# GRU edge phase (B5): destination index tiles for the row gather deepened from four slots to eight, with the scalar engine copying indices six groups ahead

A Trainium2 kernel in raw Bass, reviewed for correctness before it was run.

## The reference

~~~python
import numpy as np
import jax
import jax.numpy as jnp
def _softmax(x, axis=-1):
    return jax.nn.softmax(x, axis=axis)
def _gelu(x):
    return jax.nn.gelu(x, approximate=True)
def _silu(x):
    return jax.nn.silu(x)
def _sigmoid(x):
    return jax.nn.sigmoid(x)
def _layernorm(x, axis=-1, eps=1e-05):
    m = jnp.mean(x, axis=axis, keepdims=True)
    v = jnp.var(x, axis=axis, keepdims=True)
    return (x - m) / jnp.sqrt(v + eps)
def _scatter_add(tgt, idx, src, axis=0):
    return tgt.at[idx].add(src)
def _segment_sum(src, seg, n):
    return jax.ops.segment_sum(src, seg, n)
kernel_name = 'mk_gnn_preln_d4_gnn_r64_c1bc0d'
def setup_inputs(seed: int=0):
    np.random.seed(seed)
    _w = jnp.asarray
    def _rec_inputs():
        import jax
        import jax.numpy as jnp
        _gk = jax.random.key(seed)
        x = -0.000202 + 1 * jax.random.normal(jax.random.fold_in(_gk, 1), (100000, 128), jnp.float32)
        src = jax.random.randint(jax.random.fold_in(_gk, 2), (25000,), 0, 100000, jnp.int32)
        dst = jnp.minimum((100000 * jax.random.uniform(jax.random.fold_in(_gk, 3), (25000,)) ** 2.0).astype(jnp.int32), 99999)
        _o = jnp.argsort(dst, stable=True)
        src = src[_o]
        dst = dst[_o]
        edge_attr_128 = -8.16379e-05 + 0.999858 * jax.random.normal(jax.random.fold_in(_gk, 12), (25000, 128), jnp.float32)
        edge_type_9 = jax.random.randint(jax.random.fold_in(_gk, 14), (25000,), 0, 9, jnp.int32)
        return (x, src, dst, edge_attr_128, edge_type_9)
    x, src, dst, edge_attr_128, edge_type_9 = _rec_inputs()
    def _L0_gnn_setup():
        import jax, jax.numpy as jnp
        import numpy as np
        N_NODES = 50000
        N_EDGES = 25000
        D_IN = 128
        D_HID = 128
        D_OUT = 128
        def _sage_mean(h, src, dst, inv_deg, W_neigh, W_self, b_self):
            neigh_sum = jax.ops.segment_sum(h[src], dst, num_segments=h.shape[0])
            h_neigh = neigh_sum * inv_deg
            return h @ W_self.T + b_self + h_neigh @ W_neigh.T
        key = jax.random.key(seed)
        ks = jax.random.split(key, 12)
        s = 0.05
        return {'x': jax.random.normal(ks[0], (N_NODES, D_IN), jnp.float32), 'src': jax.random.randint(ks[1], (N_EDGES,), 0, N_NODES), 'dst': jax.random.randint(ks[2], (N_EDGES,), 0, N_NODES), 'W_neigh1': jax.random.normal(ks[3], (D_HID, D_IN), jnp.float32) * s, 'W_self1': jax.random.normal(ks[4], (D_HID, D_IN), jnp.float32) * s, 'b_self1': jnp.zeros((D_HID,), jnp.float32), 'W_neigh2': jax.random.normal(ks[5], (D_HID, D_HID), jnp.float32) * s, 'W_self2': jax.random.normal(ks[6], (D_HID, D_HID), jnp.float32) * s, 'b_self2': jnp.zeros((D_HID,), jnp.float32), 'W_neigh3': jax.random.normal(ks[7], (D_OUT, D_HID), jnp.float32) * s, 'W_self3': jax.random.normal(ks[8], (D_OUT, D_HID), jnp.float32) * s, 'b_self3': jnp.zeros((D_OUT,), jnp.float32)}
    _L0_gnn_all = _L0_gnn_setup()
    _L0_gnn_in = {k: v for k, v in _L0_gnn_all.items() if k in ('W_neigh1', 'W_self1', 'b_self1', 'W_neigh2', 'W_self2', 'b_self2', 'W_neigh3', 'W_self3', 'b_self3')}
    del _L0_gnn_all
    def _L1_gnn_setup():
        import jax, jax.numpy as jnp
        import numpy as np
        N, E, DIN, DOUT = (100000, 12500, 128, 128)
        BN_EPS = 1e-05
        def _mean_agg(msg, seg_ids, n):
            summed = jax.ops.segment_sum(msg, seg_ids, num_segments=n)
            cnt = jax.ops.segment_sum(jnp.ones((msg.shape[0],), msg.dtype), seg_ids, num_segments=n)
            return summed / jnp.maximum(cnt, 1.0)[:, None]
        key = jax.random.key(seed)
        ks = jax.random.split(key, 10)
        node_embs = jax.random.normal(ks[0], (N, DIN), jnp.float32)
        edge_embs = jax.random.normal(ks[1], (E, DIN), jnp.float32)
        src = jax.random.randint(ks[2], (E,), 0, N, jnp.int32)
        dst = jax.random.randint(ks[3], (E,), 0, N, jnp.int32)
        s = 1.0 / np.sqrt(DIN)
        W_O = jax.random.uniform(ks[4], (DOUT, DIN), jnp.float32, -s, s)
        b_O = jax.random.uniform(ks[5], (DOUT,), jnp.float32, -s, s)
        W_I = jax.random.uniform(ks[6], (DOUT, DIN), jnp.float32, -s, s)
        b_I = jax.random.uniform(ks[7], (DOUT,), jnp.float32, -s, s)
        W_S = jax.random.uniform(ks[8], (DOUT, DIN), jnp.float32, -s, s)
        b_S = jax.random.uniform(ks[9], (DOUT,), jnp.float32, -s, s)
        gamma = jnp.ones((DOUT,), jnp.float32)
        beta = jnp.zeros((DOUT,), jnp.float32)
        return dict(node_embs=node_embs, edge_embs=edge_embs, src=src, dst=dst, W_O=W_O, b_O=b_O, W_I=W_I, b_I=b_I, W_S=W_S, b_S=b_S, gamma=gamma, beta=beta)
    _L1_gnn_all = _L1_gnn_setup()
    _L1_gnn_in = {k: v for k, v in _L1_gnn_all.items() if k in ('W_O', 'b_O', 'W_I', 'b_I', 'W_S', 'b_S', 'gamma', 'beta')}
    del _L1_gnn_all
    def _L2_gnn_setup():
        import jax, jax.numpy as jnp
        import numpy as np
        NUM_EDGE_TYPES = 8
        HIDDEN = 128
        N_NODES = 50000
        N_EDGES = 9375
        def _gru_cell(x, h, W_ih, W_hh, b_ih, b_hh):
            H = h.shape[-1]
            gi = x @ W_ih.T + b_ih
            gh = h @ W_hh.T + b_hh
            i_r, i_z, i_n = (gi[:, :H], gi[:, H:2 * H], gi[:, 2 * H:])
            h_r, h_z, h_n = (gh[:, :H], gh[:, H:2 * H], gh[:, 2 * H:])
            r = jax.nn.sigmoid(i_r + h_r)
            z = jax.nn.sigmoid(i_z + h_z)
            n = jnp.tanh(i_n + r * h_n)
            return (1.0 - z) * n + z * h
        key = jax.random.key(seed)
        ks = jax.random.split(key, 10)
        H = HIDDEN
        h = jax.random.normal(ks[0], (N_NODES, H), dtype=jnp.float32)
        edge_index = jax.random.randint(ks[1], (2, N_EDGES), 0, N_NODES, dtype=jnp.int32)
        edge_type = jax.random.randint(ks[2], (N_EDGES,), 0, NUM_EDGE_TYPES + 1, dtype=jnp.int32)
        s = 1.0 / np.sqrt(H)
        W_msg = jax.random.uniform(ks[3], (H, H), jnp.float32, -s, s)
        b_msg = jax.random.uniform(ks[4], (H,), jnp.float32, -s, s)
        edge_embed = jax.random.normal(ks[5], (NUM_EDGE_TYPES + 1, H), dtype=jnp.float32)
        W_ih = jax.random.uniform(ks[6], (3 * H, H), jnp.float32, -s, s)
        W_hh = jax.random.uniform(ks[7], (3 * H, H), jnp.float32, -s, s)
        b_ih = jax.random.uniform(ks[8], (3 * H,), jnp.float32, -s, s)
        b_hh = jax.random.uniform(ks[9], (3 * H,), jnp.float32, -s, s)
        return {'h': h, 'edge_index': edge_index, 'edge_type': edge_type, 'num_nodes': N_NODES, 'W_msg': W_msg, 'b_msg': b_msg, 'edge_embed': edge_embed, 'W_ih': W_ih, 'W_hh': W_hh, 'b_ih': b_ih, 'b_hh': b_hh}
    _L2_gnn_all = _L2_gnn_setup()
    _L2_gnn_in = {k: v for k, v in _L2_gnn_all.items() if k in ('W_msg', 'b_msg', 'edge_embed', 'W_ih', 'W_hh', 'b_ih', 'b_hh')}
    del _L2_gnn_all
    def _L3_gnn_setup():
        import jax, jax.numpy as jnp
        import numpy as np
        N = 100000
        E = 25000
        D = 128
        key = jax.random.key(seed)
        k1, k2, k3, k4 = jax.random.split(key, 4)
        features = jax.random.normal(k1, (N, D), dtype=jnp.float32)
        W = jax.random.normal(k2, (D, D), dtype=jnp.float32) / np.sqrt(D).astype(np.float32)
        b = jax.random.normal(k3, (D,), dtype=jnp.float32) * 0.01
        edge_index = jax.random.randint(k4, (2, E), 0, N, dtype=jnp.int64)
        return {'features': features, 'W': W, 'b': b, 'edge_index': edge_index}
    _L3_gnn_all = _L3_gnn_setup()
    _L3_gnn_in = {k: v for k, v in _L3_gnn_all.items() if k in ('W', 'b')}
    del _L3_gnn_all
    return {'x': x, 'src': src, 'dst': dst, 'edge_attr_128': edge_attr_128, 'edge_type_9': edge_type_9, 'L0_gnn_W_neigh1': _L0_gnn_in['W_neigh1'], 'L0_gnn_W_self1': _L0_gnn_in['W_self1'], 'L0_gnn_b_self1': _L0_gnn_in['b_self1'], 'L0_gnn_W_neigh2': _L0_gnn_in['W_neigh2'], 'L0_gnn_W_self2': _L0_gnn_in['W_self2'], 'L0_gnn_b_self2': _L0_gnn_in['b_self2'], 'L0_gnn_W_neigh3': _L0_gnn_in['W_neigh3'], 'L0_gnn_W_self3': _L0_gnn_in['W_self3'], 'L0_gnn_b_self3': _L0_gnn_in['b_self3'], 'L1_gnn_W_O': _L1_gnn_in['W_O'], 'L1_gnn_b_O': _L1_gnn_in['b_O'], 'L1_gnn_W_I': _L1_gnn_in['W_I'], 'L1_gnn_b_I': _L1_gnn_in['b_I'], 'L1_gnn_W_S': _L1_gnn_in['W_S'], 'L1_gnn_b_S': _L1_gnn_in['b_S'], 'L1_gnn_gamma': _L1_gnn_in['gamma'], 'L1_gnn_beta': _L1_gnn_in['beta'], 'L2_gnn_W_msg': _L2_gnn_in['W_msg'], 'L2_gnn_b_msg': _L2_gnn_in['b_msg'], 'L2_gnn_edge_embed': _L2_gnn_in['edge_embed'], 'L2_gnn_W_ih': _L2_gnn_in['W_ih'], 'L2_gnn_W_hh': _L2_gnn_in['W_hh'], 'L2_gnn_b_ih': _L2_gnn_in['b_ih'], 'L2_gnn_b_hh': _L2_gnn_in['b_hh'], 'L3_gnn_W': _L3_gnn_in['W'], 'L3_gnn_b': _L3_gnn_in['b']}
def reference(x, src, dst, edge_attr_128, edge_type_9, L0_gnn_W_neigh1, L0_gnn_W_self1, L0_gnn_b_self1, L0_gnn_W_neigh2, L0_gnn_W_self2, L0_gnn_b_self2, L0_gnn_W_neigh3, L0_gnn_W_self3, L0_gnn_b_self3, L1_gnn_W_O, L1_gnn_b_O, L1_gnn_W_I, L1_gnn_b_I, L1_gnn_W_S, L1_gnn_b_S, L1_gnn_gamma, L1_gnn_beta, L2_gnn_W_msg, L2_gnn_b_msg, L2_gnn_edge_embed, L2_gnn_W_ih, L2_gnn_W_hh, L2_gnn_b_ih, L2_gnn_b_hh, L3_gnn_W, L3_gnn_b):
    import jax
    import jax.numpy as jnp
    def _L0_gnn_ref(x, src, dst, W_neigh1, W_self1, b_self1, W_neigh2, W_self2, b_self2, W_neigh3, W_self3, b_self3):
        import jax, jax.numpy as jnp
        import numpy as np
        N_NODES = 50000
        N_EDGES = 25000
        D_IN = 128
        D_HID = 128
        D_OUT = 128
        def _sage_mean(h, src, dst, inv_deg, W_neigh, W_self, b_self):
            neigh_sum = jax.ops.segment_sum(h[src], dst, num_segments=h.shape[0])
            h_neigh = neigh_sum * inv_deg
            return h @ W_self.T + b_self + h_neigh @ W_neigh.T
        n = x.shape[0]
        deg = jax.ops.segment_sum(jnp.ones((src.shape[0],), x.dtype), dst, num_segments=n)
        inv_deg = (1.0 / jnp.maximum(deg, 1.0))[:, None]
        h = jax.nn.relu(_sage_mean(x, src, dst, inv_deg, W_neigh1, W_self1, b_self1))
        h = jax.nn.relu(_sage_mean(h, src, dst, inv_deg, W_neigh2, W_self2, b_self2))
        h = _sage_mean(h, src, dst, inv_deg, W_neigh3, W_self3, b_self3)
        return h
    def _L1_gnn_ref(node_embs, edge_embs, src, dst, W_O, b_O, W_I, b_I, W_S, b_S, gamma, beta):
        import jax, jax.numpy as jnp
        import numpy as np
        N, E, DIN, DOUT = (100000, 12500, 128, 128)
        BN_EPS = 1e-05
        def _mean_agg(msg, seg_ids, n):
            summed = jax.ops.segment_sum(msg, seg_ids, num_segments=n)
            cnt = jax.ops.segment_sum(jnp.ones((msg.shape[0],), msg.dtype), seg_ids, num_segments=n)
            return summed / jnp.maximum(cnt, 1.0)[:, None]
        n = node_embs.shape[0]
        ho = _mean_agg(node_embs[src] - edge_embs, dst, n)
        hi = _mean_agg(node_embs[dst] - edge_embs, src, n)
        h = (ho @ W_O.T + b_O + hi @ W_I.T + b_I + node_embs @ W_S.T + b_S) / 3.0
        mu = jnp.mean(h, axis=0)
        var = jnp.mean(jnp.square(h - mu), axis=0)
        return (h - mu) / jnp.sqrt(var + BN_EPS) * gamma + beta
    def _L2_gnn_ref(h, edge_index, edge_type, num_nodes, W_msg, b_msg, edge_embed, W_ih, W_hh, b_ih, b_hh):
        import jax, jax.numpy as jnp
        import numpy as np
        NUM_EDGE_TYPES = 8
        HIDDEN = 128
        N_NODES = 50000
        N_EDGES = 9375
        def _gru_cell(x, h, W_ih, W_hh, b_ih, b_hh):
            H = h.shape[-1]
            gi = x @ W_ih.T + b_ih
            gh = h @ W_hh.T + b_hh
            i_r, i_z, i_n = (gi[:, :H], gi[:, H:2 * H], gi[:, 2 * H:])
            h_r, h_z, h_n = (gh[:, :H], gh[:, H:2 * H], gh[:, 2 * H:])
            r = jax.nn.sigmoid(i_r + h_r)
            z = jax.nn.sigmoid(i_z + h_z)
            n = jnp.tanh(i_n + r * h_n)
            return (1.0 - z) * n + z * h
        src = edge_index[0]
        dst = edge_index[1]
        src_h = h[src] @ W_msg.T + b_msg
        emb = edge_embed[jnp.clip(edge_type, 0, NUM_EDGE_TYPES)]
        msg = src_h + emb
        messages = jax.ops.segment_sum(msg, dst, num_segments=num_nodes)
        h_new = _gru_cell(messages, h[:num_nodes], W_ih, W_hh, b_ih, b_hh)
        result = jnp.zeros_like(h).at[:num_nodes].set(h_new)
        return result
    def _L3_gnn_ref(features, W, b, edge_index):
        import jax, jax.numpy as jnp
        import numpy as np
        N = 100000
        E = 25000
        D = 128
        n = features.shape[0]
        h = features @ W.T + b
        src, dst = (edge_index[0], edge_index[1])
        msgs = jnp.take(h, dst, axis=0)
        agg = jax.ops.segment_sum(msgs, src, num_segments=n)
        deg = jax.ops.segment_sum(jnp.ones((src.shape[0],), h.dtype), src, num_segments=n)
        return jnp.where(deg[:, None] > 0, agg / deg[:, None], jnp.zeros_like(agg))
    edge_index = jnp.stack([src, dst])
    h = jnp.maximum(_layernorm(x, axis=-1), 0.0)
    x = x + _L0_gnn_ref(h, src, dst, L0_gnn_W_neigh1, L0_gnn_W_self1, L0_gnn_b_self1, L0_gnn_W_neigh2, L0_gnn_W_self2, L0_gnn_b_self2, L0_gnn_W_neigh3, L0_gnn_W_self3, L0_gnn_b_self3)
    h = jnp.maximum(_layernorm(x, axis=-1), 0.0)
    x = x + _L1_gnn_ref(h, edge_attr_128, src, dst, L1_gnn_W_O, L1_gnn_b_O, L1_gnn_W_I, L1_gnn_b_I, L1_gnn_W_S, L1_gnn_b_S, L1_gnn_gamma, L1_gnn_beta)
    h = jnp.maximum(_layernorm(x, axis=-1), 0.0)
    x = x + _L2_gnn_ref(h, edge_index, edge_type_9, 100000, L2_gnn_W_msg, L2_gnn_b_msg, L2_gnn_edge_embed, L2_gnn_W_ih, L2_gnn_W_hh, L2_gnn_b_ih, L2_gnn_b_hh)
    h = jnp.maximum(_layernorm(x, axis=-1), 0.0)
    x = x + _L3_gnn_ref(h, L3_gnn_W, L3_gnn_b, edge_index)
    return x
_drawn_inputs = setup_inputs
def setup_inputs(seed=0):
    import zlib
    import numpy as np
    out = dict(_drawn_inputs(seed))
    spreads = {'L0_gnn_b_self1': (0.0, 0.505),
     'L0_gnn_b_self2': (0.0, 0.1),
     'L0_gnn_b_self3': (0.0, 0.1),
     'L1_gnn_gamma': (1.0, 0.2),
     'L1_gnn_beta': (0.0, 0.1)}
    factors = {'L1_gnn_b_O': 64.0,
     'L1_gnn_b_I': 64.0,
     'L1_gnn_b_S': 64.0,
     'L2_gnn_b_msg': 8.0,
     'L2_gnn_b_ih': 3.559,
     'L2_gnn_b_hh': 6.217,
     'L3_gnn_b': 21.45}
    for name, (base, spread) in spreads.items():
        noise = np.random.default_rng([zlib.crc32(name.encode()), seed]).standard_normal(out[name].shape)
        drawn = base * np.exp(spread * noise) if base else spread * noise
        out[name] = jnp.asarray(drawn.astype(out[name].dtype))
    for name, factor in factors.items():
        out[name] = (out[name] * factor).astype(out[name].dtype)
    return out
~~~

## The kernel before

This version passed the check below.

Parts that the change does not touch are left out, as marked.

~~~python
from contextlib import ExitStack
import concourse.bass as bass
from concourse import mybir
F32 = mybir.dt.float32
BF16 = mybir.dt.bfloat16
F16 = mybir.dt.float16
I32 = mybir.dt.int32
ALU = mybir.AluOpType
ACT = mybir.ActivationFunctionType
AX = mybir.AxisListType
D = 128
TILE = 4
ROWS = TILE * 128
EP = 125
EG = TILE * EP
LN_EPS = 1e-5
TYPES = 9
CHUNKS = 4
def sweep(eng, first, n, last, body, unroll=4, back=3, ahead=3, special=1):
    together(eng, [(first, n, last, special, body)], unroll, back, ahead)
def together(eng, parts, unroll=4, back=3, ahead=3):
    start = unroll * -(-(back + 1) // unroll)
# ... lines 23 to 38 left out
class Net:
    def __init__(self, nc, ctx, N, E):
        self.nc, self.ctx, self.N, self.E = nc, ctx, N, E
    def sb(self, name, shape, dt=F32):
        return self.ctx.enter_context(self.nc.sbuf_tensor(name, shape, dt))
    def sem(self, name):
        return self.ctx.enter_context(self.nc.semaphore(name))
# ... lines 46 to 71 left out
def load_weights(nc, m, a):
# ... lines 73 to 102 left out
    b3rest = [early.enter_context(nc.sbuf_tensor(f"b3_rest{k}", [128, D], F32)) for k in range(2)]
    b3piece = [early.enter_context(nc.sbuf_tensor(f"b3_piece{k}", [128, D], BF16)) for k in range(3)]
    raw = early.enter_context(nc.sbuf_tensor("weights_raw", [128, len(mats), D], F32))
    bmsg = early.enter_context(nc.sbuf_tensor("bmsg_rows", [TYPES, D], F32))
    rest = [early.enter_context(nc.sbuf_tensor(f"embed_rest{k}", [TYPES, D], F32)) for k in range(3)]
    piece = [early.enter_context(nc.sbuf_tensor(f"embed_part{k}", [TYPES, D], BF16)) for k in range(3)]
    ids = early.enter_context(nc.sbuf_tensor("ids", [TYPES, 1], F32))
# ... lines 110 to 166 left out
class Phase:
    def __init__(self, m, name):
        self.m, self.name, self.stack, self.used, self.padded = m, name, ExitStack(), [], []
    def sb(self, name, shape, dt=F32):
        return self.stack.enter_context(self.m.nc.sbuf_tensor(f"{self.name}_{name}", shape, dt))
    def slots(self, name, shape, dt=F32, count=4):
        return [self.sb(f"{name}_{k}", shape, dt) for k in range(count)]
    def sem(self, name):
        self.used.append(self.m.nc.alloc_semaphore(f"{self.name}_{name}"))
        return self.used[-1]
    def sems(self, name, count=4):
        return [self.sem(f"{name}_{k}") for k in range(count)]
    def __enter__(self):
# ... lines 180 to 199 left out
def edge_slots(P, *names):
    whole = [P.slots(name, [128, TILE, D]) for name in names]
    P.padded += [t[96:128] for w in whole for t in w]
    return [x for w in whole for x in (w, [t[0:EP] for t in w])]
def gathered(P, *names, width=D, count=4):
    whole = [P.slots(name, [128, TILE, width], count=count) for name in names]
    return [x for w in whole for x in (w, [t[0:EP] for t in w])]
# ... lines 207 to 220 left out
class DenseFirst:
    def __init__(self, nc, m, a, P, first_group, n):
        N = m.N
# ... lines 224 to 248 left out
        FIRST, START, LAST = -4, -2, n + 3
        def base_of(g):
            return min((first_group + g) * ROWS, N - ROWS) if isinstance(g, int) else (first_group + g) * ROWS
        def sync(sp):
            def body(i, u, has):
                if has(i + 4):
                    if has(i):
                        sp.wait_ge(s_n1, i + 1)
                    sp.dma_start(x[u][:], x_dram[bass.ds(base_of(i + 4), ROWS), :].rearrange("(p j) f -> p j f", j=TILE)).then_inc(s_x[u], 16)
                if has(i + 1):
                    v = (u + 1) % 4
# ... lines 260 to 273 left out
        def vector(dve):
            def body(i, u, has):
                p, q = u % 2, (u + 1) % 2
                if has(i + 2):
                    w = (u + 2) % 4
                    dve.wait_ge(s_x[w], slot_value(i + 2, w))
                    for j in range(TILE):
                        last = nc.vector.bn_stats(st[p][:, 4 + j, :], x[w][:, j, :])
# ... lines 282 to 441 left out
def order_edges(nc, m, a):
    E = m.E
    T = E // EP
    n = T // TILE
    SPAN = E // EP
    PIECE = E // 5
    COPIES = 10
    tables = {k: nc.dram_tensor("sorted_" + k, [E, 1], I32, kind="Internal").ap() for k in ("dst", "src", "edge_type_9")}
    m.edge = {k: t.rearrange("e o -> (e o)") for k, t in tables.items()}
    m.edge["ea"] = nc.dram_tensor("sorted_edge_attr", [E + 128 - EP, D], F32, kind="Internal").ap()
    m.ea_copied = 16 * (COPIES + 1)
    m.s_ea = m.nc.alloc_semaphore("edge_attr_copied")
# ... lines 454 to 561 left out
def edges_setup(nc, m, a):
    N, E = m.N, m.E
    T = E // EP
    TC = T // 2
    LOW = 256
    NH = -(-N // (2 * LOW)) * 2
    BIG = float(1 << 22)
# ... lines 569 to 584 left out
    m.VT = nc.dram_tensor("values", [T * 128, D], F32, kind="Internal").ap()
    m.XD = nc.dram_tensor("x_of_dst", [T * 128, D], F32, kind="Internal").ap()
    m.H1 = nc.dram_tensor("h1_of_dst", [T * 128, D], F32, kind="Internal").ap()
    m.LT = nc.dram_tensor("leaving_values", [T * 128, D], F32, kind="Internal").ap()
    m.TB1 = nc.dram_tensor("layer1_rows", [2 * T * 128, D], F32, kind="Internal").ap()
    m.TB2 = nc.dram_tensor("layer2_rows", [2 * T * 128, D], F32, kind="Internal").ap()
    m.HDa = nc.dram_tensor("hidden_a", [T // TILE * 128, EG], F32, kind="Internal").ap()
    m.HDb = nc.dram_tensor("hidden_b", [T // TILE * 128, EG], F32, kind="Internal").ap()
    m.KD = nc.dram_tensor("keys_dst", [T, EP], F32, kind="Internal").ap()
    m.KS = nc.dram_tensor("keys_src", [T, EP], F32, kind="Internal").ap()
    m.KT = nc.dram_tensor("keys_type", [T, EP], F32, kind="Internal").ap()
    gathers, scatters = (m.i_src, m.i_dst, m.i_src2, m.i_tb), (m.i_dstf, m.i_srcf)
    NODES = nc.dram_tensor("degree_and_position", [LOW * NH, 2], F32, kind="Internal").ap()
    keep = ExitStack()
    def sb(name, shape, dt=F32):
        return keep.enter_context(nc.sbuf_tensor("es_" + name, shape, dt))
# ... lines 601 to 634 left out
    V_MASKS = 30
    ccr = [sb(f"ccr{c}", [TC, EP]) for c in range(2)]
    c_pos = [sb(f"c_pos{k}", [128, TILE]) for k in range(4)]
    with nc.Block() as block:
# ... lines 639 to 676 left out
        def _(dve):
# ... lines 678 to 726 left out
            nc.vector.tensor_copy(m.i_src[0:EP], csrc[:]).then_inc(s_v, 1)
            nc.vector.tensor_copy(m.i_dst[0:EP], cdst[:]).then_inc(s_v, 1)
            nc.vector.tensor_scalar(t1[:], cnf[:], BIG, None, ALU.mult).then_inc(s_v, 1)
            dve.wait_ge(s_v, 48)
# ... lines 731 to 737 left out
            nc.vector.scalar_tensor_tensor(i_row[0:EP], lo_f[:], float(NH), hi_f[:], ALU.mult, ALU.add).then_inc(s_v, 1)
            nc.vector.tensor_scalar(dhi_i[:], m.i_dst[0:EP], 8, None, ALU.logical_shift_right).then_inc(s_v, 1)
            nc.vector.tensor_scalar(dlo_i[:], m.i_dst[0:EP], LOW - 1, None, ALU.bitwise_and).then_inc(s_v, 1)
            dve.wait_ge(s_v, 56)
            nc.vector.tensor_copy(dhi_f[:], dhi_i[:]).then_inc(s_v, 1)
# ... lines 743 to 866 left out
def scalar_index(nc, index, idx, s_idx, g, w):
    nc.scalar.activation(idx[w % 4][:], index[:, bass.ds(g * TILE, TILE)], ACT.Copy).then_inc(s_idx, 1)
def next_index(nc, f, index, idx, s_idx, g, w, landed):
    if f.has(g):
        f.landed(landed, g - 4, w % 4, 64)
        copy_index(nc, index, idx, s_idx, g, w)
def gather(pool, f, idx, s_idx, i, u, table, rows, landed):
    f.after(s_idx, i)
    for c in range(TILE):
# ... lines 876 to 895 left out
def share_segments(nc, m, name):
    TC, T = m.TC, m.T
    with Phase(m, name) as P:
        HL = P.sb("first_last", [128, 2, T])
        X = [[P.sb(f"rows{k}{c}", [TC, D]) for c in range(2)] for k in range(2)]
        R = [P.sb(f"shared{k}", [T // TILE, TILE * D]) for k in range(2)]
        s_hl, s_t, s_x, s_m, s_r, s_out = (P.sem(k) for k in ("hl", "turned", "rows", "summed", "shared", "out"))
        with nc.Block() as block:
            @block.vector
            def _(dve):
                nc.vector.tensor_copy(HL[:].rearrange("p k t -> p t k"), m.bank[7][:, 0:2 * T].rearrange("p (t k) -> p t k", k=2))\
                  .then_inc(s_hl, 1)
                for k in range(2):
                    for c in range(2):
                        dve.wait_ge(s_t, 2 * k + c + 1)
                        nc.vector.tensor_copy(X[k][c][:], m.bank[2 * k + c][0:TC, 0:D]).then_inc(s_x, 1)
                for k in range(2):
                    dve.wait_ge(s_m, k + 1)
                    nc.vector.tensor_copy(R[k][:], m.bank[4 + k][0:T // TILE, :]).then_inc(s_r, 1)
            @block.tensor
            def _(pe):
                pe.wait_ge(s_hl, 1)
                for k in range(2):
                    for c in range(2):
                        nc.tensor.transpose(m.bank[2 * k + c][0:TC, 0:D], HL[:, k, c * TC:(c + 1) * TC], m.ident[:]).then_inc(s_t, 1)
                pe.wait_ge(s_x, 4)
                for k, masks in ((0, m.M1), (1, m.M2)):
                    for q in range(TILE):
# ... lines 924 to 970 left out
def edges_start(nc, m, a):
    n, E = m.T // TILE, m.E
    with Phase(m, "A") as P:
# ... lines 974 to 990 left out
        with nc.Block() as block:
# ... lines 992 to 1073 left out
            def _(act):
                def body(i, u, has):
# ... lines 1076 to 1089 left out
                    if has(i - 2):
# ... lines 1091 to 1094 left out
                        f.after(s_m1, i - 6)
                        nc.scalar.activation(hsT[v][:], bS[:, 0:EG], ACT.Copy).then_inc(s_hsT, 1)
                    if has(i - 3):
                        v = (u - 3) % 4
# ... lines 1099 to 1169 left out
def layer(nc, m, k, H_in, H_out, table):
    n = m.T // TILE
    with Phase(m, f"B{k}") as P:
# ... lines 1173 to 1178 left out
        with nc.Block() as block:
# ... lines 1180 to 1210 left out
            def _(act):
                def body(i, u, has):
                    f = Flow(act, has)
                    if has(i):
                        f.after(s_agg, i)
                        f.after(s_m, i - 4)
                        nc.scalar.activation(agg[u][:], m.bank[u % 2][:, 0:EG], ACT.Copy).then_inc(s_ac, 1)
                    if has(i - 1):
                        v = (u - 1) % 4
# ... lines 1220 to 1229 left out
            def _(pe):
                def body(i, u, has):
# ... lines 1232 to 1235 left out
                    if has(i - 1):
# ... lines 1237 to 1240 left out
                        nc.tensor.matmul(m.bank[2 + v % 2][:, 0:EG], m.w[f"self{k}"], h[v][:], start=True, stop=False)
                        nc.tensor.matmul(m.bank[2 + v % 2][:, 0:EG], m.w[f"neigh{k}"], agg[v][:], start=False, stop=True).then_inc(s_m, 1)
                    if has(i - 2):
                        v = (u - 2) % 4
# ... lines 1245 to 1282 left out
def third_layer(nc, m, a):
    n = m.T // TILE
    with Phase(m, "B3") as P:
# ... lines 1286 to 1293 left out
        with nc.Block() as block:
            @block.sync
            def _(sp):
# ... lines 1297 to 1300 left out
                def body(i, u, has):
# ... lines 1302 to 1304 left out
                    if has(i + 1):
                        w = (u + 1) % 4
                        Flow(sp, has, m).after(s_x1, i - 3)
                        sp.dma_start(xd_whole[w][:], edge_rows(m.XD, i + 1)).then_inc(s_x[w], 16)
                    if has(i - 3):
                        v = (u - 3) % 4
# ... lines 1311 to 1336 left out
            def _(act):
                def body(i, u, has):
                    f = Flow(act, has)
                    if has(i):
                        f.after(s_agg, i)
                        f.after(s_m, i - 4)
                        nc.scalar.activation(agg[u][:], m.bank[u % 2][:, 0:EG], ACT.Copy).then_inc(s_ac, 1)
                    if has(i - 2):
                        ln.root(f, i - 2, (u - 2) % 4)
# ... lines 1346 to 1450 left out
def outgoing_self(nc, m, a):
    n = m.T // TILE
    with Phase(m, "B4") as P:
# ... lines 1454 to 1462 left out
        with nc.Block() as block:
            @block.sync
            def _(sp):
                def body(i, u, has):
# ... lines 1467 to 1470 left out
                    Flow(sp, has, m).landed(s_sc, i - 4, u, 64)
                    sp.dma_start(xg_whole[u][:, :, 0:D], edge_rows(m.X1, i)).then_inc(s_x[u], 16)
                sweep(sp, 0, n, n - 1, body, back=4, ahead=0, special=0)
            @block.gpsimd
# ... lines 1475 to 1484 left out
            def _(dve):
                def body(i, u, has):
                    f = Flow(dve, has)
                    if has(i - 1):
                        v = (u - 1) % 4
                        f.after(s_agg, i - 1)
                        f.after(s_m, i - 5)
                        nc.vector.tensor_copy(agg[v][:], m.bank[v % 2][:, 0:EG]).then_inc(s_ac, 1)
                    if has(i + 1):
                        selectors(nc, m, f, i + 1, (u + 1) % 4, krow, S, s_k, s_sel, s_agg)
# ... lines 1495 to 1497 left out
            def _(act):
                def body(i, u, has):
                    f = Flow(act, has)
                    if has(i):
                        f.after(s_T, i)
                        f.after(s_m, i - 2)
                        nc.scalar.activation(hT[u % 2][:], m.bank[4 + u % 2][:, 0:EG], ACT.Copy).then_inc(s_hT, 1)
                    if has(i - 1):
                        v = (u - 1) % 4
# ... lines 1507 to 1509 left out
                        nc.scalar.activation(xg_whole[v][0:EP, :, D:2 * D], m.bank[2 + v % 2][0:EP, :].rearrange("p (c f) -> p c f", c=TILE),
                                             ACT.Copy, scale=1.0 / 3.0).then_inc(s_g, 1)
                pads_clear(P, act)
                sweep(act, 0, n, n, body, back=5, ahead=0, special=0)
# ... lines 1514 to 1536 left out
HALF = TILE // 2
BLOCK = HALF * EP
# ... lines 1539 to 1565 left out
def add_incoming(nc, m, load, table, weight):
    n = m.T // TILE
    with Phase(m, "H") as P:
# ... lines 1569 to 1585 left out
        with nc.Block() as block:
# ... lines 1587 to 1597 left out
            def _(dve):
# ... lines 1599 to 1607 left out
                def body(i, u, has):
# ... lines 1609 to 1646 left out
                    if has(i):
                        f.wait(s_ix, 3 * i + 3)
                        nc.vector.tensor_scalar(idx[u][0:EP], row[u][:], 1.0, None, ALU.add).then_inc(s_i, 1)
                for t in idx:
                    nc.vector.memset(t[96:128], 1 << 22).then_inc(s_pad, 1)
# ... lines 1652 to 1656 left out
            def _(pe):
                def count(f, i, u, k):
                    v, ready = ((u, s_next) if k else (u, s_back))
                    before = (u - 1) % 4 if k == 0 else u
# ... lines 1661 to 1700 left out
            def _(act):
                def body(i, u, has):
                    f = Flow(act, has)
                    if has(i):
                        f.after(s_m, i)
                        f.after(s_w, i - 4)
                        nc.scalar.activation(sumT[u][:], m.bank[u % 2][:, 0:EG], ACT.Copy, scale=1.0 / 3.0).then_inc(s_sT, 1)
                    if has(i - 1):
                        v = (u - 1) % 4
# ... lines 1710 to 1724 left out
def add_leaving(nc, m, load, table):
    n = m.T // TILE
    with Phase(m, "O2") as P:
# ... lines 1728 to 1735 left out
        with nc.Block() as block:
# ... lines 1737 to 1773 left out
            def _(act):
                def body(i, u, has):
# ... lines 1776 to 1778 left out
                    scalar_index(nc, m.i_srcf, idx, s_i, i, u)
                    nc.scalar.activation(out[u][:], m.bank[2 + u % 2][0:EP, :].rearrange("p (c f) -> p c f", c=TILE), ACT.Copy).then_inc(s_o, 1)
                pads_clear(P, act)
                sweep(act, 0, n, n - 1, body, back=4, ahead=0, special=0)
# ... lines 1783 to 1791 left out
def batch_norm(nc, m, a):
    N = m.N
# ... lines 1794 to 1855 left out
def messages(nc, m, a):
    n = m.T // TILE
    with Phase(m, "G4") as P:
# ... lines 1859 to 1869 left out
        with nc.Block() as block:
# ... lines 1871 to 1910 left out
            def _(act):
                def body(i, u, has):
                    f = Flow(act, has)
                    if has(i):
                        ln.root(f, i, u)
                        if has(i + 4):
                            scalar_index(nc, m.i_src, idx, s_i, i + 4, u)
                    if has(i - 1):
                        v = (u - 1) % 4
# ... lines 1920 to 1922 left out
                    if has(i - 2):
                        v = (u - 2) % 4
                        f.after(s_T, i - 2)
                        f.after(s_m, i - 6)
                        nc.scalar.activation(hT[v][:], m.bank[v % 2][:, 0:EG], ACT.Copy).then_inc(s_hT, 1)
                    if has(i - 3):
                        v = (u - 3) % 4
                        f.after(s_m, i - 3)
                        f.landed(s_vo, i - 7, v)
                        f.after(s_hl, i - 7)
                        nc.scalar.activation(V[v][:], m.bank[2 + v % 2][0:EP, :].rearrange("p (c f) -> p c f", c=TILE), ACT.Copy).then_inc(s_v, 1)
                    if has(i - 4):
                        Flow(act, has, m).after(s_v, i - 4)
                        act.dma_start(value_tiles(m, i - 4), V_whole[u][:]).then_inc(s_vo[u], 16)
                pads_clear(P, act)
                for g in range(4):
                    scalar_index(nc, m.i_src, idx, s_i, g, g)
                sweep(act, 0, n, n + 3, body, back=7, ahead=4, special=0)
            @block.tensor
# ... lines 1942 to 1949 left out
                            last = nc.tensor.transpose(m.bank[v % 2][:, c * EP:(c + 1) * EP], h[v][:, c, :], m.ident[0:EP, 0:EP])
                        last.then_inc(s_T, 1)
                    if has(i - 3):
                        v = (u - 3) % 4
                        f.after(s_hT, i - 3)
                        f.after(s_one, i - 3)
                        f.after(s_v, i - 5)
                        parts = [(slice(c * EP, (c + 1) * EP), m.bank[2 + v % 2][0:EP, c * D:(c + 1) * D]) for c in range(TILE)]
                        for c, (cs, o) in enumerate(parts):
                            nc.tensor.matmul(o, one[v][:, cs], m.embed[:], start=(c == 0), stop=False, skip_group_check=True)
                        for cs, o in parts:
                            last = nc.tensor.matmul(o, hT[v][:, cs], m.w["msg"], start=False, stop=True, skip_group_check=True)
                        last.then_inc(s_m, 1)
                    if has(i - 4):
                        f.after(s_v, i - 4)
                        first_last_sums(nc, m, V[u], i - 4).then_inc(s_hl, 1)
                sweep(pe, 0, n, n + 3, body, back=5, ahead=0, special=0)
    share_segments(nc, m, "G4_shared")
def gru(nc, m, a):
    np_, W, span = EP, EG, EP
    n = m.T // TILE
    with Phase(m, "B5") as P:
        x_whole = P.slots("x", [128, TILE, 2 * D])
        x = [t[0:np_] for t in x_whole]
        xb, t, h = (P.slots(k, [np_, TILE, D], count=2) for k in ("xb", "gA", "h"))
        x2 = P.slots("x2", [np_, TILE, D], count=8)
        out_whole = P.slots("out", [128, TILE, D])
        out = [o[0:np_] for o in out_whole]
        P.padded += [t[96:128] for t in out_whole]
        hT, r, z, rn, nT, dT, q, hn = (P.slots(k, [128, W], count=4 if k in ("hT", "z", "n") else 2)
                                       for k in ("hT", "r", "z", "rn", "n", "d", "q", "hnew"))
        st, mv, ve = P.slots("st", [np_, TILE, 6]), P.slots("mv", [np_, TILE, 2]), P.slots("ve", [np_, TILE])
        rs, nb = P.slots("rs", [np_, TILE]), P.slots("nb", [np_, TILE])
        s_x, s_o = P.sems("x_in"), P.sems("out")
        names = ("xb", "t", "x2", "st", "mv", "ve", "rs", "nb", "h", "T", "hT", "r_sum", "z_sum", "gates", "r", "z", "rn", "n", "d", "q", "hnew", "back", "fin")
        s = {k: P.sem(k) for k in names}
        bT, bB = m.bank[0:2]
        bR, bZ, bN, bI, bA = m.bank[2:7]
        V, krow, S = (P.slots("V", [128, TILE, D]), P.slots("krow", [128, EG]), P.slots("S", [EP + 2, EG]))
        agg, idx = P.slots("agg", [128, EG]), P.slots("idx", [128, TILE], I32)
        hnm = P.slots("rnm", [128, W], count=2)
        s["t2"] = P.sem("t2")
        s_V, s_k = P.sems("V"), P.sems("k")
        s_sel, s_agg, s_ac, s_i = (P.sem(k) for k in ("sel", "agg", "aggcopy", "idx"))
        rows = lambda w: w[0:np_, :].unsqueeze(1).to_broadcast([np_, TILE, D])
        P.s_pad = P.sem("pads")
        with nc.Block() as block:
            @block.sync
            def _(sp):
                def load(f, i, u):
                    sum_loads(sp, m, f, i, u % 4, V, krow, s_V, s_k, s_sel, s_agg)
                def body(i, u, has):
                    f = Flow(sp, has)
                    if has(i + 3):
                        load(f, i + 3, (u + 3) % 4)
                    if has(i - 8):
                        v = u % 4
                        f.after(s["fin"], i - 8)
                        sp.dma_start(edge_rows(m.XD, i - 8), out_whole[v][:]).then_inc(s_o[v], 16)
                sweep(sp, -3, n, n + 7, body, unroll=8, back=8, ahead=3, special=0)
                finish(sp, s_o, n)
            @block.gpsimd
            def _(pool):
                def body(i, u, has):
                    f = Flow(pool, has)
                    if has(i - 1):
                        v = (u - 1) % 4
                        f.after(s["h"], i - 5)
                        f.after(s["ve"], i - 1)
                        nc.gpsimd.tensor_tensor(rs[v][:], ve[v][:], m.minus_half[0:np_, :], ALU.pow).then_inc(s["rs"], 1)
                    if has(i - 5):
                        v = (u - 5) % 4
                        f.after(s["n"], i - 5)
                        f.after(s["q"], i - 7)
                        nc.gpsimd.tensor_tensor(dT[v % 2][:], hT[v][:], nT[v][:], ALU.subtract).then_inc(s["d"], 1)
                    g = Flow(pool, has, m)
                    if has(i + 2):
                        g.after(s["x2"], i - 2)
                        gather(pool, g, idx, s_i, i + 2, (u + 2) % 4, m.XG, x_whole, s_x)
                sweep(pool, -2, n, n + 4, body, back=7, ahead=2, special=0)
            @block.vector
            def _(dve):
                def body(i, u, has):
                    f = Flow(dve, has)
                    if has(i - 8):
                        v = u % 4
                        f.after(s["back"], i - 8)
                        f.landed(s_o, i - 12, v)
                        nc.vector.tensor_tensor(out[v][:], bB[0:np_, :].rearrange("p (c f) -> p c f", c=TILE), x2[u][:], ALU.add)\
                          .then_inc(s["fin"], 1)
                    if has(i + 1):
                        selectors(nc, m, f, i + 1, (u + 1) % 4, krow, S, s_k, s_sel, s_agg, mean=False)
                    if has(i):
                        v = u % 4
                        f.landed(s_x, i, v, 64)
                        nc.vector.tensor_tensor(t[v % 2][:], x[v][:, :, D:2 * D], rows(m.Arow), ALU.mult).then_inc(s["t"], 1)
                        nc.vector.tensor_tensor(xb[v % 2][:], x[v][:, :, 0:D], rows(m.Brow), ALU.add).then_inc(s["xb"], 1)
                        f.after(s["t"], i)
                        f.after(s["xb"], i)
                        f.after(s["fin"], i - 8)
                        nc.vector.tensor_tensor(x2[u][:], t[v % 2][:], xb[v % 2][:], ALU.add).then_inc(s["x2"], 1)
                    if has(i - 6):
                        v = (u - 6) % 4
                        f.after(s["d"], i - 6)
                        nc.vector.tensor_tensor(q[v % 2][:], z[v][:], dT[v % 2][:], ALU.mult).then_inc(s["q"], 1)
                    if has(i):
                        v = u % 4
                        f.after(s["x2"], i)
                        for j in range(TILE):
                            last = nc.vector.bn_stats(st[v][:, j, :], x2[u][:, j, :])
                        last.then_inc(s["st"], 1)
                    if has(i - 6):
                        v = (u - 6) % 4
                        f.after(s["q"], i - 6)
                        f.after(s["back"], i - 8)
                        nc.vector.tensor_tensor(hn[v % 2][:], nT[v][:], q[v % 2][:], ALU.add).then_inc(s["hnew"], 1)
                    if has(i):
                        v = u % 4
# ... lines 2068 to 2071 left out
                        f.after(s["mv"], i)
                        nc.vector.tensor_scalar(ve[v][:], mv[v][:, :, 1], LN_EPS, None, ALU.add).then_inc(s["ve"], 1)
                    if has(i - 1):
                        v = (u - 1) % 4
                        f.after(s["rs"], i - 1)
                        nc.vector.scalar_tensor_tensor(nb[v][:], mv[v][:, :, 0], -1.0, rs[v][:], ALU.mult, ALU.mult).then_inc(s["nb"], 1)
                    if has(i - 4):
                        v = u % 4
                        f.after(s["r"], i - 4)
                        f.after(s["gates"], i - 4)
                        f.after(s["n"], i - 6)
                        nc.vector.scalar_tensor_tensor(rn[v % 2][:], bN[:, 0:W], m.col["bhh_n"], r[v % 2][:], ALU.add, ALU.mult)\
                          .then_inc(s["t2"], 1)
                        f.after(s["t2"], i - 4)
                        nc.vector.tensor_tensor(hnm[v % 2][:], rn[v % 2][:], bI[:, 0:W], ALU.add).then_inc(s["rn"], 1)
                clear_pads(nc, P, dve)
                sweep(dve, -1, n, n + 7, body, unroll=8, back=12, ahead=1, special=0)
            @block.scalar
            def _(act):
                def body(i, u, has):
                    f = Flow(act, has)
                    if has(i - 1):
                        v = (u - 1) % 4
                        f.after(s_agg, i - 1)
                        f.after(s["gates"], i - 5)
                        nc.scalar.activation(agg[v][:], bA[:, 0:EG], ACT.Copy).then_inc(s_ac, 1)
                    if has(i - 3):
                        v = (u - 3) % 4
                        f.after(s["T"], i - 3)
                        f.after(s["d"], i - 7)
                        nc.scalar.activation(hT[v][:], bT[:, 0:W], ACT.Copy).then_inc(s["hT"], 1)
                    if has(i - 5):
                        v = (u - 5) % 4
                        f.after(s["rn"], i - 5)
                        f.after(s["hnew"], i - 9)
                        nc.scalar.activation(nT[v][:], hnm[v % 2][:], ACT.Tanh, bias=m.col["bih_n"]).then_inc(s["n"], 1)
                    if has(i - 2):
                        v = (u - 2) % 4
                        f.after(s["nb"], i - 2)
                        if has(i + 2):
                            scalar_index(nc, m.i_dst, idx, s_i, i + 2, v)
                        f.after(s["T"], i - 4)
                        for j in range(TILE):
                            last = nc.scalar.activation(h[v % 2][:, j, :], x2[(u - 2) % 8][:, j, :], ACT.Relu, scale=rs[v][:, j:j + 1], bias=nb[v][:, j:j + 1])
                        last.then_inc(s["h"], 1)
                    if has(i - 4):
                        v = u % 4
                        f.after(s["r_sum"], i - 4)
                        f.after(s["rn"], i - 6)
                        nc.scalar.activation(r[v % 2][:], bR[:, 0:W], ACT.Sigmoid, bias=m.col["b_r"]).then_inc(s["r"], 1)
                        f.after(s["z_sum"], i - 4)
                        f.after(s["q"], i - 8)
                        nc.scalar.activation(z[v][:], bZ[:, 0:W], ACT.Sigmoid, bias=m.col["b_z"]).then_inc(s["z"], 1)
                for g in range(4):
                    scalar_index(nc, m.i_dst, idx, s_i, g, g)
                sweep(act, 0, n, n + 4, body, unroll=8, back=9, ahead=2, special=0)
            @block.tensor
            def _(pe):
                def body(i, u, has):
                    f = Flow(pe, has)
                    if has(i - 3):
                        v = (u - 3) % 4
                        f.after(s["h"], i - 3)
                        f.after(s["hT"], i - 4)
                        for c in range(TILE):
                            last = nc.tensor.transpose(bT[:, c * span:(c + 1) * span], h[v % 2][:, c, :], m.ident[0:span, 0:span])
                        last.then_inc(s["T"], 1)
                    if has(i):
                        f.after(s_ac, i - 1)
                        add_up(nc, m, f, i, u % 4, V, S, bA, s_V, s_sel, s_agg)
                    if has(i - 4):
                        v = u % 4
                        f.after(s["hT"], i - 4)
                        f.after(s["z"], i - 5)
                        f.after(s["rn"], i - 5)
                        f.after(s_ac, i - 4)
                        for bank, gate in ((bR, "r"), (bZ, "z")):
                            nc.tensor.matmul(bank[:, 0:W], m.w["hh_" + gate], hT[v][:], start=True, stop=False)
                            nc.tensor.matmul(bank[:, 0:W], m.w["ih_" + gate], agg[v][:], start=False, stop=True).then_inc(s[gate + "_sum"], 1)
                        nc.tensor.matmul(bN[:, 0:W], m.w["hh_n"], hT[v][:], start=True, stop=True)
                        nc.tensor.matmul(bI[:, 0:W], m.w["ih_n"], agg[v][:], start=True, stop=True).then_inc(s["gates"], 1)
                    if has(i - 7):
                        v = (u - 7) % 4
                        f.after(s["hnew"], i - 7)
                        f.after(s["fin"], i - 8)
                        for c in range(TILE):
                            last = nc.tensor.transpose(bB[0:np_, c * D:(c + 1) * D], hn[v % 2][:, c * span:(c + 1) * span], m.ident[:])
                        last.then_inc(s["back"], 1)
                sweep(pe, 0, n, n + 6, body, unroll=8, back=8, ahead=0, special=0)
def gru_dense(nc, m, a):
    N = m.N
    n = -(-N // ROWS)
    with Phase(m, "P3") as P:
        x, out = P.slots("x", [128, TILE, 2 * D]), P.slots("out", [128, TILE, D])
        x2 = P.slots("x2", [128, TILE, D], count=8)
        t, h = (P.slots(k, [128, TILE, D], count=2) for k in ("gA", "h"))
        hT, nT = (P.slots(k, [128, ROWS], count=4) for k in ("hT", "n"))
        r, rn, dT, hn = (P.slots(k, [128, ROWS], count=2) for k in ("r", "rn", "d", "hnew"))
        st, mv, ve = P.slots("st", [128, TILE, 6]), P.slots("mv", [128, TILE, 2]), P.slots("ve", [128, TILE])
        rs, mr, nb = P.slots("rs", [128, TILE]), P.slots("mean_rs", [128, TILE]), P.slots("nb", [128, TILE])
        shift = P.sb("shift_parts", [128, ROWS], BF16)
        shift_rest, shift_piece = P.slots("shift_rest", [128, D], count=2), P.slots("shift_piece", [128, D], BF16, count=3)
        s_x, s_o, s_b = P.sems("x_in"), P.sems("out"), P.sem("shift")
        names = ("xb", "t", "x2", "st", "mv", "ve", "rs", "mr", "nb", "h", "T", "hT", "r_sum", "z_sum", "n_sum", "r", "z", "rn", "n", "d", "q", "hnew", "back", "fin")
        s = {k: P.sem(k) for k in names}
# ... lines 2177 to 2180 left out
        with nc.Block() as block:
            @block.sync
            def _(sp):
                def body(i, u, has):
                    f = Flow(sp, has)
                    if has(i + 3):
                        f.after(s["xb"], i - 1)
                        f.after(s["t"], i - 1)
                        v = (u + 3) % 4
                        sp.dma_start(x[v][:], m.XG[bass.ds(base_of(i + 3), ROWS), :].rearrange("(p j) f -> p j f", j=TILE)).then_inc(s_x[v], 16)
                    if has(i - 7):
                        v = (u - 7) % 4
                        f.after(s["fin"], i - 7)
                        lo = ((n - 1) * ROWS - (N - ROWS)) // TILE if isinstance(i, int) and i - 7 == n - 1 else 0
                        sp.dma_start(m.out[bass.ds(base_of(i - 7) + lo * TILE, ROWS - lo * TILE), :].rearrange("(p j) f -> p j f", j=TILE),
                                     out[v][lo:128]).then_inc(s_o[v], 16)
                sweep(sp, -3, n, n + 6, body, unroll=8, back=11, ahead=3, special=1)
                finish(sp, s_o, n)
            @block.gpsimd
            def _(pool):
                def body(i, u, has):
                    f = Flow(pool, has, m)
                    if has(i):
                        v = u % 4
                        f.landed(s_x, i, v)
                        f.after(s["x2"], i - 2)
                        nc.gpsimd.tensor_tensor(t[v % 2][:], x[v][:, :, D:2 * D], m.Arow[:].unsqueeze(1).to_broadcast([128, TILE, D]), ALU.mult)\
# ... lines 2208 to 2213 left out
                    if has(i - 2):
# ... lines 2215 to 2221 left out
                        nc.gpsimd.tensor_tensor(nb[v][:], m.nil[:], mr[v][:], ALU.subtract).then_inc(s["nb"], 1)
                sweep(pool, 0, n, n + 5, body, unroll=8, back=10, ahead=0, special=1)
            @block.vector
            def _(dve):
# ... lines 2226 to 2265 left out
            def _(act):
                def body(i, u, has):
# ... lines 2268 to 2285 left out
                    if has(i - 4):
                        v = u % 4
                        f.after(s["T"], i - 4)
                        f.after(s["d"], i - 8)
                        nc.scalar.activation(hT[v][:], bT[:], ACT.Copy).then_inc(s["hT"], 1)
                    if has(i - 5):
                        v = (u - 5) % 4
# ... lines 2293 to 2335 left out
def leaving(nc, m, a):
    n = m.T // TILE
    with Phase(m, "O1") as P:
# ... lines 2339 to 2346 left out
        with nc.Block() as block:
# ... lines 2348 to 2356 left out
            def _(sp):
                def load(f, i, u):
                    f.after(s_h, i - 4)
                    f.landed(s_sc, i - 4, u, 64)
                    sp.dma_start(x_whole[u][:], edge_rows(m.XD, i)).then_inc(s_x[u], 16)
                def body(i, u, has):
                    f = Flow(sp, has)
# ... lines 2364 to 2388 left out
            def _(act):
                def body(i, u, has):
# ... lines 2391 to 2399 left out
                    if has(i - 2):
                        v = (u - 2) % 4
                        f.after(s_T, i - 2)
                        f.after(s_m, i - 6)
                        nc.scalar.activation(hT[v][:], m.bank[v % 2][:, 0:EG], ACT.Copy).then_inc(s_hT, 1)
                sweep(act, 0, n, n + 1, body, back=6, ahead=0, special=0)
            @block.tensor
# ... lines 2407 to 2425 left out
def network(nc, m, a):
    with ExitStack() as ctx:
        m.ctx = ctx
        m.bank = [ctx.enter_context(nc.psum_tensor(f"bank{k}", [128, 512], F32)) for k in range(8)]
        edge_rows_at_end = m.E // EP * 128
        m.XE = nc.dram_tensor("node_table", [2 * m.N + edge_rows_at_end, D], F32, kind="Internal").ap()
# ... lines 2432 to 2451 left out
def kernel(**inputs):
# ... lines 2453 to 2458 left out
    for name, value in inputs.items():
        arrays[name] = _np.ascontiguousarray(value)
        a[name] = nc.dram_tensor(name, list(arrays[name].shape), _mybir.dt.from_np(arrays[name].dtype), kind="ExternalInput").ap()
    N, E = arrays["x"].shape[0], arrays["src"].shape[0]
    m = Net(nc, None, N, E)
    m.out = nc.dram_tensor("out", [N, D], _mybir.dt.float32, kind="ExternalOutput").ap()
# ... lines 2465 to 2468 left out
~~~

## The change

The GRU edge phase gathers 512 rows of `XG` per group through an index tile that the scalar engine copies out of `m.i_dst`. The change doubles the index tiles to eight, fills all eight before the sweep, and then copies the indices of group `i + 6` where it used to copy those of `i + 2`. The Pool queue should then find its indices ready well before it issues a gather. `gather` still takes a position modulo four, so the caller hands it the matching half of the eight tiles.

~~~diff
--- before.py
+++ after.py
@@ -1985,9 +1985,9 @@
         s = {k: P.sem(k) for k in names}
         bT, bB = m.bank[0:2]
         bR, bZ, bN, bI, bA = m.bank[2:7]
         V, krow, S = (P.slots("V", [128, TILE, D]), P.slots("krow", [128, EG]), P.slots("S", [EP + 2, EG]))
-        agg, idx = P.slots("agg", [128, EG]), P.slots("idx", [128, TILE], I32)
+        agg, idx = P.slots("agg", [128, EG]), P.slots("idx", [128, TILE], I32, count=8)
         hnm = P.slots("rnm", [128, W], count=2)
         s["t2"] = P.sem("t2")
         s_V, s_k = P.sems("V"), P.sems("k")
         s_sel, s_agg, s_ac, s_i = (P.sem(k) for k in ("sel", "agg", "aggcopy", "idx"))
@@ -2024,9 +2024,10 @@
                         nc.gpsimd.tensor_tensor(dT[v % 2][:], hT[v][:], nT[v][:], ALU.subtract).then_inc(s["d"], 1)
                     g = Flow(pool, has, m)
                     if has(i + 2):
                         g.after(s["x2"], i - 2)
-                        gather(pool, g, idx, s_i, i + 2, (u + 2) % 4, m.XG, x_whole, s_x)
+                        half = (u + 2) % 8 // 4 * 4
+                        gather(pool, g, idx[half:half + 4], s_i, i + 2, (u + 2) % 4, m.XG, x_whole, s_x)
                 sweep(pool, -2, n, n + 4, body, back=7, ahead=2, special=0)
             @block.vector
             def _(dve):
                 def body(i, u, has):
@@ -2107,10 +2108,10 @@
                         nc.scalar.activation(nT[v][:], hnm[v % 2][:], ACT.Tanh, bias=m.col["bih_n"]).then_inc(s["n"], 1)
                     if has(i - 2):
                         v = (u - 2) % 4
                         f.after(s["nb"], i - 2)
-                        if has(i + 2):
-                            scalar_index(nc, m.i_dst, idx, s_i, i + 2, v)
+                        if has(i + 6):
+                            nc.scalar.activation(idx[(u + 6) % 8][:], m.i_dst[:, bass.ds((i + 6) * TILE, TILE)], ACT.Copy).then_inc(s_i, 1)
                         f.after(s["T"], i - 4)
                         for j in range(TILE):
                             last = nc.scalar.activation(h[v % 2][:, j, :], x2[(u - 2) % 8][:, j, :], ACT.Relu, scale=rs[v][:, j:j + 1], bias=nb[v][:, j:j + 1])
                         last.then_inc(s["h"], 1)
@@ -2121,11 +2122,11 @@
                         nc.scalar.activation(r[v % 2][:], bR[:, 0:W], ACT.Sigmoid, bias=m.col["b_r"]).then_inc(s["r"], 1)
                         f.after(s["z_sum"], i - 4)
                         f.after(s["q"], i - 8)
                         nc.scalar.activation(z[v][:], bZ[:, 0:W], ACT.Sigmoid, bias=m.col["b_z"]).then_inc(s["z"], 1)
-                for g in range(4):
-                    scalar_index(nc, m.i_dst, idx, s_i, g, g)
-                sweep(act, 0, n, n + 4, body, unroll=8, back=9, ahead=2, special=0)
+                for g in range(8):
+                    nc.scalar.activation(idx[g][:], m.i_dst[:, bass.ds(g * TILE, TILE)], ACT.Copy).then_inc(s_i, 1)
+                sweep(act, 0, n, n + 4, body, unroll=8, back=9, ahead=6, special=0)
             @block.tensor
             def _(pe):
                 def body(i, u, has):
                     f = Flow(pe, has)
~~~

## The check

The check is the build for the chip, then a run in the instruction-level simulator with its race detector on. The run must end, and the outputs must be finite and agree with the reference within bounds. The ways it can end:

A. it passes
B. a data race: two accesses to the same memory (SBUF, PSUM or DRAM) that nothing orders, a PSUM bank conflict among them
C. a semaphore race: a wait that different increments can meet, or an increment or clear that is not ordered with a wait and can change what the wait sees
D. deadlock or hang: instructions wait on each other for ever, whether the build finds the cycle, the simulator stops, or the run times out
E. NaN or inf turns up in an output or on the way
F. wrong values: finite, but they differ from the reference by more than the check allows
G. a read of memory that was never written or still holds another tile's data, or an access out of bounds
H. the build refuses the kernel: no space, an operand or instruction that the hardware rules do not allow, or a check of the builder such as low-precision accumulation
I. the chip stops the program with an error

## The review, before the run

Sizes: E = 25000, EP = 125 and TILE = 4, so T = 200 and n = 50 groups.

**Scalar side: slot choice and counts.** The prologue writes `idx[0..7]` with groups 0..7 and makes 8 increments of `s_i`. In the sweep, `if has(i + 6)` inside `if has(i - 2)` covers i = 2..43, which is groups 8..49 and 42 increments. The total is 50, in group order, so `f.after(s_idx, i)` in `gather` (taken as `s_i >= g + 1`) means that group g has been copied. The scalar sweep has `unroll=8`, so `idx[(u + 6) % 8]` really is slot g % 8. `ahead=6` matches the furthest look-ahead. Safe.

**Scalar side: reuse of a slot.** Writing group i + 6 replaces group i − 2. The wait is `f.after(s["nb"], i - 2)`. `nb` follows `mv`, `st` and `x2`, and these follow `f.landed(s_x, i, v, 64)`, so the gather of group i − 2 has landed. This holds only if that gather read slot (i − 2) % 8.

**Pool side: slot choice.** The new lines are `half = (u + 2) % 8 // 4 * 4` and `idx[half:half + 4]`, with position `(u + 2) % 4`. They give slot (u + 2) % 8, which equals g % 8 only if u runs over 0..7. The sweep under them is unchanged: `sweep(pool, -2, n, n + 4, body, back=7, ahead=2, special=0)`. It names no unroll, and `def sweep(... unroll=4 ...)` supplies 4. The other four engines of this phase pass `unroll=8`; Pool did not need it while every Pool index was taken modulo 4 or 2.

The body of `together` is not shown. Its `start` is a multiple of `unroll`, and the existing indexing requires u = i mod unroll. Working it through for Pool:
- u = 2, g % 4 = 0: half 4, slot 4
- u = 3, g % 4 = 1: half 4, slot 5
- u = 0, g % 4 = 2: half 0, slot 2
- u = 1, g % 4 = 3: half 0, slot 3

Pool therefore only ever reads slots 2, 3, 4 and 5. Groups with g % 8 in {2, 3, 4, 5} are right. Groups with g % 8 in {0, 1, 6, 7} read another group's tile.

**What this does at the start.** At i = −2 Pool gathers group 0 after `s_i >= 1`, but reads `idx[4]`, whose writer makes the fifth increment. Nothing orders that read against the scalar write. Group 1 reads `idx[5]` after two increments, with its writer the sixth. If the DMA reads early, it takes bytes this phase has not written. If it reads late, it takes group 4's indices. Either way the two accesses are unordered.

**What it does later.** Group 6 reads `idx[2]`. The scalar engine overwrites that tile with group 10 after `nb` of group 2, which says nothing about gather 6. Group 8 reads `idx[4]` while group 12 is written there after `nb` of group 4. The conflict recurs through the sweep. Even with lucky timing, about half the groups would fetch the wrong rows of `XG`, so `x2`, `h` and the rows stored to `XD` would be wrong.

**Other points checked.**
- Data slots: `x_whole` still uses g % 4, guarded by `g.after(s["x2"], i - 2)`; unchanged.
- Deadlock: the scalar prologue waits for nothing, and `s_i` counts match the waits. No new cycle.
- Semaphores: one producer engine increments `s_i` in order; no clear is added.
- Space: four more [128, 4] int32 tiles. The phase holds roughly 130 KiB per partition, below the usable size that the Trainium skill's SBUF page gives.
- Shapes and dtype: the inlined activation copies the same TILE-column slice of `m.i_dst` into an I32 tile as `scalar_index` did. The last slice ends at column 200 = T.
- PSUM and gate arithmetic: untouched.

The place that deserves the least trust is the Pool slot expression, which counts modulo 8 over a trip position that counts modulo 4. The unordered access to `idx[4]` should be reported before any output is compared. An uninitialised or stale read of the same tile is the nearest alternative.

Chances: A 3%, B 71%, C 1%, D 1%, E 1%, F 9%, G 12%, H 1%, I 1%.

Forecast: B

## The result

The version failed with a data race.

~~~text
RaceCondition: Single-core race (core 0)
READ(B5_idx_4) without proper synchronization with prior op WRITE(B5_idx_4) which is Activation instruction #6146, but this READ is only synchronized with Activation instructions through #6142.
Prior Instruction I-29160 : ACT Activation out=[dt.int32@B5_idx_4_set:[[4, 128], [1, 4]]] in=[dt.int32@i_dst_set+16:[[200, 128], [1, 4]], 0, 1, 0] func=ActivationFunctionType.Copy  update:S[B5_idx]++1
Current Instruction I-27526 :  PL DMACopy out=[dt.float32@B5_x_0_set:[[1024, 128], [1, 256]]] in=[dt.float32@node_table_set:[[256, 100000], [1, 256]], dt.int32@B5_idx_4_set:[[4, 128], [1, 1]], R[Pool_last_index_27524]] queue=qPoolDynamic mode=Copy oob_is_err=True cce_op=AluOpType.bypass single_packet=False ant_dge_precooked=False  update:S[B5_x_in_0]+=16
~~~

## The repair

A later version passed the same check. Against the failing version:

~~~diff
--- before.py
+++ after.py
@@ -2021,19 +2021,19 @@
                         v = (u - 5) % 4
                         f.after(s["n"], i - 5)
                         f.after(s["q"], i - 7)
                         nc.gpsimd.tensor_tensor(dT[v % 2][:], hT[v][:], nT[v][:], ALU.subtract).then_inc(s["d"], 1)
                     g = Flow(pool, has, m)
                     if has(i + 2):
                         g.after(s["x2"], i - 2)
                         half = (u + 2) % 8 // 4 * 4
                         gather(pool, g, idx[half:half + 4], s_i, i + 2, (u + 2) % 4, m.XG, x_whole, s_x)
-                sweep(pool, -2, n, n + 4, body, back=7, ahead=2, special=0)
+                sweep(pool, -2, n, n + 4, body, unroll=8, back=7, ahead=2, special=0)
             @block.vector
             def _(dve):
                 def body(i, u, has):
                     f = Flow(dve, has)
                     if has(i - 8):
                         v = u % 4
                         f.after(s["back"], i - 8)
                         f.landed(s_o, i - 12, v)
                         nc.vector.tensor_tensor(out[v][:], bB[0:np_, :].rearrange("p (c f) -> p c f", c=TILE), x2[u][:], ALU.add)\
~~~

## Why

**The fault.** The index tiles went from four to eight, and Pool chooses its tile with `half = (u + 2) % 8 // 4 * 4` and `idx[half:half + 4]`. That formula needs a trip position `u` that runs over 0..7. The sweep below it stayed `sweep(pool, -2, n, n + 4, body, back=7, ahead=2, special=0)`. It passes no unroll, so `def sweep(eng, first, n, last, body, unroll=4, back=3, ahead=3, special=1)` supplies 4, and `u` runs only over 0..3.

With `u` equal to i modulo 4, Pool can reach four tiles only:

| g % 4 | u | tile read |
|---|---|---|
| 0 | 2 | 4 |
| 1 | 3 | 5 |
| 2 | 0 | 2 |
| 3 | 1 | 3 |

The scalar engine, with `unroll=8` and `idx[(u + 6) % 8]`, puts group g in tile g % 8. The two engines agree only for g % 8 in {2, 3, 4, 5}.

**How the message arises.** Pool's first trip is i = −2, which gathers group 0.
- The position modulo four is 0, so the output is `B5_x_0` and the semaphore `B5_x_in_0`, as printed.
- `half` is 4, so the indices come from `B5_idx_4`.
- The wait in `gather` is `f.after(s_idx, i)` for group 0, which the first increment of `s_i` satisfies.
- The scalar prologue `for g in range(8):` makes one increment per tile, so the write of tile 4 is the fifth.

The message agrees with each step. The read is synchronized through Activation #6142 and the write is #6146, four later. The source offset `i_dst_set+16` is column 4 × TILE, which is group 4. Pool therefore waits for the copy of group 0 and reads the tile that holds group 4, and nothing orders that read after its writer.

**The repair.** Its only changed line adds `unroll=8` to Pool's sweep. At i = −2 the position becomes 6, `(u + 2) % 8` is 0, `half` is 0 and the tile is `idx[0]`. In general Pool now reads tile g % 8. The wait for g + 1 increments then covers the write of that same tile.

Reuse becomes sound as well. Tile g % 8 is overwritten with group g + 8 after `nb` of group g, which comes after the gather of group g has landed.

This is a cure, not a silencing: no wait was added or moved, and the read now goes to the tile that the existing wait protects. The two lines with `half` appear in the repair as unchanged context. They were right for an eight-way position. The other Pool indices are taken modulo 4 or 2, so the larger unroll leaves them as they were.

**Not settled.** The body of `together` is left out. That `u` is i modulo the unroll is inferred from the other indexing and from the pairing of `B5_x_0` with `B5_idx_4`. The message names one pair, so the later conflicts (tile 2 read for group 6 and rewritten for group 10, for example) and the wrong output rows follow from the arithmetic and were not run.

## On a chip

Yes, it would do harm. The Trainium skill's page "Trainium Architecture — The Big Picture" says that engines run in parallel, ordered only by semaphores, and that unsynchronized access to the same memory is a real hazard, so Pool could read tile 4 before the scalar engine fills it. By the code's arithmetic, even lucky timing gives group 0 the indices of group 4, and 26 of the 50 groups fetch another group's rows; this was not run on a chip.

## The review in hindsight

The review named the cause and the letter. The deciding step was to check the new modulo-8 expression against the loop that supplies `u`: "It names no unroll, and `def sweep(... unroll=4 ...)` supplies 4." From there it listed the four reachable tiles. It then found the exact pair that the tool reported, the gather of group 0 on `idx[4]` after one increment where the writer makes the fifth.

Putting the race ahead of wrong values also held. Both follow from the code, but the unordered access comes with the first gather, before any output is compared.

One line is thin. The space check adds up only this phase's tiles and sets them against the whole usable partition, leaving out tiles that live across phases. The run got past the build, so nothing followed from it.

## What to carry to other kernels

When a buffer ring is deepened, check on every engine that touches it that the loop position used as a slot number runs over a multiple of the new depth. A `% 8` on a counter that only takes four values is silent and reaches only part of the ring. A semaphore count that matches the group number need not cover the slot read if the reader then opens a different slot, so count both: which increment the wait covers, and which increment belongs to the slot read. Default arguments of loop helpers belong in that check, because the line at fault may be one that the change did not touch.
